# A change to a kernel

A Trainium2 kernel in Tile. Each change is traced through the code before it is run; then its result is given, and at the end why.

## The kernel

This version passes the check below. Parts that the changes do not touch are left out, as marked.

~~~python
from contextlib import ExitStack
import concourse.bass as bass
import concourse.tile as tile
from concourse import mybir
from concourse._compat import with_exitstack
F32 = mybir.dt.float32
I32 = mybir.dt.int32
AF = mybir.ActivationFunctionType
OP = mybir.AluOpType
AX = mybir.AxisListType
P = 128
D = 128
H = 2
C = D // H
MSG = 64
TD = 32
ED = TD + MSG
GT = 4
GE = GT * P
LOG_GE = 9
RW = MSG + 3
# ... lines 22 to 34 left out
T = 8
CE = T * P
NN = P // H
NC = 105
EW = ED + 1
MID = P // 2 - 1
BITS = 8
EC = ED + 2 * BITS
FW = 1 + D + EC
# ... lines 44 to 48 left out
def general(ctx: ExitStack, tc: tile.TileContext, x, src, dst, edge_attr_64, edge_weight, node_vec,
            time_w, time_b, conv1, conv2, bn_g, bn_b, out):
    nc = tc.nc
    N = x.shape[0]
    E = src.shape[0]
    NB = -(-N // P)
    NP = NB * P
    NF = N // P
    NR = N - NF * P
    EP = next(p for p in range(P, 0, -1) if E % p == 0)
    EC = E // EP
    G = E // GE + NB
    const = ctx.enter_context(tc.tile_pool(name="const", bufs=1))
    dram = ctx.enter_context(tc.tile_pool(name="dram", bufs=1, space=bass.MemoryType.DRAM))
# ... lines 63 to 72 left out
    ident = const.tile([P, P], F32, name="ident")
    nc.vector.tensor_scalar(ident, jp, 0.0, None, op0=OP.is_equal)
    before = const.tile([P, P], F32, name="before")
    nc.vector.tensor_scalar(before, jp, 0.0, None, op0=OP.is_gt)
    ones = const.tile([P, P], F32, name="ones")
    nc.vector.memset(ones, 1.0)
    row = const.tile([P, 1], F32, name="row")
    nc.gpsimd.iota(row, pattern=[[0, 1]], base=0, channel_multiplier=1, allow_small_or_imprecise_dtypes=True)
    row1 = const.tile([P, 1], F32, name="row1")
    nc.vector.tensor_scalar(row1, row, 1.0, None, op0=OP.add)
    def bcast(name, ap, n):
        t = const.tile([P, n], F32, name=name)
        nc.sync.dma_start(t, bass.AP(tensor=ap.tensor, offset=ap.offset, ap=[[0, P], [1, n]]))
# ... lines 86 to 92 left out
    dsti = op.tile([EP, EC], I32, name="dsti")
    nc.sync.dma_start(dsti, dst.rearrange("(p j) -> p j", j=EC))
    srci = op.tile([EP, EC], I32, name="srci")
    nc.sync.dma_start(srci, src.rearrange("(p j) -> p j", j=EC))
    ew = op.tile([EP, EC], F32, name="ew")
    nc.sync.dma_start(ew, edge_weight.rearrange("(p j) -> p j", j=EC))
# ... lines 99 to 109 left out
    for c, w in ((1, conv1), (2, conv2)):
# ... lines 111 to 114 left out
        for i, m in enumerate("kvs"):
            nc.sync.dma_start(wkvs[:, i, :], w["W" + m])
            b = w["b" + m]
            nc.sync.dma_start(bkvs[:, i, :], bass.AP(tensor=b.tensor, offset=b.offset, ap=[[0, P], [1, D]]))
# ... lines 119 to 124 left out
    tw = bcast("tw", time_w, TD)
    tb = bcast("tb", time_b, TD)
# ... lines 127 to 130 left out
    step = RW * GT * (-(-64 // GT))
    zeros = op.tile([P, step], F32, name="zeros")
    nc.gpsimd.memset(zeros, 0.0)
    for s in range(0, span, step):
        n = min(step, span - s)
        nc.scalar.dma_start(flat[:, s:s + n], zeros[:, :n])
    hi_i = op.tile([EP, EC], I32, name="hi_i")
    nc.vector.tensor_scalar(hi_i, dsti, 7, None, op0=OP.arith_shift_right)
    lo_i = op.tile([EP, EC], I32, name="lo_i")
    nc.vector.tensor_scalar(lo_i, dsti, P - 1, None, op0=OP.bitwise_and)
    hi = op.tile([EP, EC], F32, name="hi")
    nc.vector.tensor_copy(hi, hi_i)
    lo1 = op.tile([EP, EC], F32, name="lo1")
    nc.vector.tensor_scalar(lo1, lo_i, 1.0, None, op0=OP.add)
    srcf = op.tile([EP, EC], F32, name="srcf")
    nc.vector.tensor_copy(srcf, srci)
    with tc.tile_pool(name="ow", bufs=2) as ow, tc.tile_pool(name="ops", bufs=1, space=bass.MemoryType.PSUM) as ops:
        per = op.tile([EP, NB], F32, name="per")
        for b in range(NB):
            oh = ow.tile([EP, EC], F32, name="oh")
            nc.vector.tensor_scalar(oh, hi, float(b), None, op0=OP.is_equal, op1=OP.add, accum_out=per[:, b:b + 1])
# ... lines 152 to 156 left out
        nc.vector.tensor_scalar(ng_i, tot, float(GE - 1), None, op0=OP.add)
# ... lines 158 to 162 left out
        nc.vector.tensor_tensor_scan(sgi, ones[:, :NB], ng, 0.0, OP.mult, OP.add)
# ... lines 164 to 166 left out
        nc.vector.scalar_tensor_tensor(off, sg[:EP], float(GE), pre, op0=OP.mult, op1=OP.add)
# ... lines 168 to 171 left out
        for b in range(NB):
            nc.vector.scalar_tensor_tensor(blk, gi, sg[:, b:b + 1], blk, op0=OP.is_ge, op1=OP.add)
        rows = const.tile([P, G], I32, name="rows")
        nc.vector.tensor_scalar(rows, blk, float(P), row, op0=OP.mult, op1=OP.add)
        same = const.tile([P, G], F32, name="same")
# ... lines 177 to 180 left out
        posf = op.tile([EP, EC], F32, name="posf")
        nc.vector.memset(posf, -1.0)
        for b in range(NB):
            oh = ow.tile([EP, EC], F32, name="oh")
            nc.vector.tensor_scalar(oh, hi, float(b), None, op0=OP.is_equal)
            run = ow.tile([EP, EC], F32, name="run")
            nc.vector.tensor_tensor_scan(run, ones[:EP, 0:1].to_broadcast([EP, EC]), oh, off[:, b:b + 1],
                                         OP.mult, OP.add)
            hit = ow.tile([EP, EC], F32, name="hit")
            nc.vector.tensor_mul(hit, run, oh)
            nc.vector.tensor_add(posf, posf, hit)
        pos = op.tile([EP, EC], I32, name="pos")
        nc.vector.tensor_copy(pos, posf)
    skip = const.tile([P, NB, D], F32, name="skip")
    def project(c, b0, n, hT, kv_d, qt_d, work, psum):
        wq, bqs, wkvs, bkvs, _ = wt[c]
# ... lines 197 to 212 left out
    with tc.tile_pool(name="pw", bufs=2) as pw, tc.tile_pool(name="pps", bufs=2, space=bass.MemoryType.PSUM) as pps:
        for b0 in range(0, NB, 4):
            n = min(4, NB - b0)
            pt = pps.tile([P, GE], F32, name="pt")
            for i in range(n):
                nc.tensor.transpose(pt[:, i * P:(i + 1) * P], xall[:, b0 + i, :], ident)
            xt = pw.tile([P, GE], F32, name="xt")
            nc.scalar.copy(xt[:, :n * P], pt[:, :n * P])
            project(1, b0, n, xt[:, :n * P], kv1_d, qt1_d, pw, pps)
    ecols = max(j for j in range(1, 26) if EC % j == 0)
    ea3 = edge_attr_64.rearrange("(p j) d -> p j d", j=EC)
    with tc.tile_pool(name="rw", bufs=3) as rwp:
        for j0 in range(0, EC, ecols):
# ... lines 226 to 231 left out
            for j in range(ecols):
                s = nc.gpsimd.indirect_dma_start(
                    out=rec_d, out_offset=bass.IndirectOffsetOnAxis(ap=pos[:, j0 + j:j0 + j + 1], axis=0),
                    in_=r[:, j, :], in_offset=None)
                tc.declare_no_dep(s.ins, group="records", reason="each edge has a slot of its own")
                tc.add_to_no_dep_group("records", s.ins)
    order.close()
    srcs = const.tile([P, G, GT], I32, name="srcs")
    dloc = const.tile([P, G, GT], F32, name="dloc")
    def encode(r, kv, work):
        def t3(name):
            return work.tile([P, GT, TD], F32, name=name)
        shape = [P, GT, TD]
# ... lines 245 to 250 left out
        nc.vector.tensor_scalar(k, arg, INV_2PI, ROUND, op0=OP.mult, op1=OP.add)
        nc.vector.tensor_scalar(k, k, ROUND, None, op0=OP.subtract)
        for part in (PI_A, PI_B, PI_C):
            nc.vector.scalar_tensor_tensor(arg, k, -part, arg, op0=OP.mult, op1=OP.add)
# ... lines 255 to 258 left out
        for a in COS[-2:0:-1]:
            nc.vector.scalar_tensor_tensor(h, h, a, z, op0=OP.add, op1=OP.mult)
        nc.scalar.activation(r[:, :, :TD], h, AF.Copy, bias=COS[0])
    def conv(c, kv_d, qt_d, agg_d):
        we = wt[c][4]
        w = 2 * D + (c == 1)
        with ExitStack() as cs:
            load = cs.enter_context(tc.tile_pool(name=f"load{c}", bufs=3))
            work = cs.enter_context(tc.tile_pool(name=f"work{c}", bufs=3))
            state = cs.enter_context(tc.tile_pool(name=f"state{c}", bufs=2))
            p_tr = cs.enter_context(tc.tile_pool(name=f"p_tr{c}", bufs=3, space=bass.MemoryType.PSUM))
            p_s = cs.enter_context(tc.tile_pool(name=f"p_s{c}", bufs=2, space=bass.MemoryType.PSUM))
            p_pt = cs.enter_context(tc.tile_pool(name=f"p_pt{c}", bufs=2, space=bass.MemoryType.PSUM))
            p_av = cs.enter_context(tc.tile_pool(name=f"p_av{c}", bufs=1, space=bass.MemoryType.PSUM))
# ... lines 273 to 278 left out
            def front(g):
                rowsg = rows[:, g:g + 1]
                eat = load.tile([ED, GE], F32, name="eat")
                if c == 1:
                    r = load.tile([P, GT, TD + RW], F32, name="r")
                    nc.sync.dma_start(r[:, :, TD:], rec_d[g * GE:(g + 1) * GE, :].rearrange("(t p) d -> p t d", p=P))
                    nc.vector.tensor_copy(srcs[:, g, :], r[:, :, ED + 1])
# ... lines 286 to 288 left out
                qt = load.tile([P, P], F32, name="qt")
                nc.gpsimd.indirect_dma_start(out=qt, out_offset=None, in_=qt_d,
                                             in_offset=bass.IndirectOffsetOnAxis(ap=rowsg, axis=0))
                kv = load.tile([P, GT, w], F32, name="kv")
                for t in range(GT):
                    nc.gpsimd.indirect_dma_start(out=kv[:, t, :], out_offset=None, in_=kv_d,
                                                 in_offset=bass.IndirectOffsetOnAxis(ap=srcs[:, g, t:t + 1], axis=0))
                if c == 1:
                    encode(r, kv, work)
                    pe = p_tr.tile([P, GE], F32, name="pe", tag="tr")
                    for t in range(GT):
                        nc.tensor.transpose(pe[:ED, t * P:(t + 1) * P], r[:, t, :ED], ident)
# ... lines 301 to 309 left out
                for t in range(GT):
                    nc.tensor.transpose(pk[:, t * P:(t + 1) * P], kve[:, t, 0, :], ident)
# ... lines 312 to 314 left out
                for t in range(GT):
                    nc.tensor.transpose(pd[:, t * P:(t + 1) * P], dloc[:, g, t:t + 1].to_broadcast([P, P]), ident)
# ... lines 317 to 319 left out
            def back(g, qt, kve, kt, mask):
                nonlocal m, den, acc
                rowsg = rows[:, g:g + 1]
                s = work.tile([P, H, GE], F32, name="s")
                top = work.tile([P, H], F32, name="top")
                for h in range(H):
                    ps = p_s.tile([P, GE], F32, name="ps")
                    nc.tensor.matmul(ps, qt[h * C:(h + 1) * C, :], kt[h * C:(h + 1) * C, :], start=True, stop=True)
                    nc.vector.tensor_tensor_reduce(s[:, h, :], ps, mask, 1.0, MASKED, OP.add, OP.max,
                                                   top[:, h:h + 1])
                mp = work.tile([P, H], F32, name="mp")
                nc.vector.tensor_scalar(mp, m, same[:, g:g + 1], fresh[:, g:g + 1], op0=OP.mult, op1=OP.add)
# ... lines 332 to 337 left out
                keep = work.tile([P, H], F32, name="keep")
                nc.scalar.activation(keep, drop, AF.Exp)
                nc.vector.tensor_scalar(keep, keep, same[:, g:g + 1], None, op0=OP.mult)
                sums = work.tile([P, H], F32, name="sums")
                pv = p_av.tile([P, H, C], F32, name="pv")
                for h in range(H):
                    nc.scalar.activation(s[:, h, :], s[:, h, :], AF.Exp, bias=neg[:, h:h + 1],
                                         accum_out=sums[:, h:h + 1])
                    pp = p_pt.tile([P, GT, P], F32, name="pp")
                    for t in range(GT):
                        nc.tensor.transpose(pp[:, t, :], s[:, h, t * P:(t + 1) * P], ident)
                    pt = work.tile([P, GT, P], F32, name="pt")
                    nc.scalar.copy(pt, pp)
                    for t in range(GT):
                        nc.tensor.matmul(pv[:, h, :], pt[:, t, :], kve[:, t, 1, h * C:(h + 1) * C],
# ... lines 353 to 355 left out
                nc.vector.tensor_mul(den, old, keep)
# ... lines 357 to 359 left out
                nc.vector.tensor_mul(acc, old, keep[:, :, None].to_broadcast([P, H, C]))
# ... lines 361 to 367 left out
                nc.gpsimd.indirect_dma_start(out=agg_d, out_offset=bass.IndirectOffsetOnAxis(ap=rowsg, axis=0),
                                             in_=res, in_offset=None)
# ... lines 370 to 374 left out
    with ExitStack() as bs:
        one = bs.enter_context(tc.tile_pool(name="bn1", bufs=1))
        pw = bs.enter_context(tc.tile_pool(name="bnw", bufs=2))
        pps = bs.enter_context(tc.tile_pool(name="bnp", bufs=2, space=bass.MemoryType.PSUM))
        hT = one.tile([P, NP], F32, name="hT")
        for b0 in range(0, NB, 4):
# ... lines 381 to 384 left out
            pt = pps.tile([P, GE], F32, name="pt")
            for i in range(n):
                nc.tensor.transpose(pt[:, i * P:(i + 1) * P], a[:, i, :], ident)
            nc.scalar.copy(hT[:, b0 * P:(b0 + n) * P], pt[:, :n * P])
        mu = one.tile([P, 1], F32, name="mu")
        nc.vector.tensor_reduce(mu, hT[:, :N], AX.X, OP.add)
# ... lines 391 to 395 left out
        nc.vector.tensor_scalar(var, var, 1.0 / N, EPS, op0=OP.mult, op1=OP.add)
# ... lines 397 to 401 left out
        for b0 in range(0, NB, 4):
# ... lines 403 to 407 left out
    with tc.tile_pool(name="ln", bufs=2) as ln:
        nb = 7
        for b0 in range(0, NB, nb):
# ... lines 411 to 417 left out
            nc.vector.tensor_reduce(mean, y, AX.X, OP.add)
# ... lines 419 to 423 left out
            nc.vector.tensor_reduce(var, sq, AX.X, OP.add)
            nc.vector.tensor_scalar(var, var, 1.0 / D, EPS, op0=OP.mult, op1=OP.add)
# ... lines 426 to 435 left out
def load_features(nc, pl, mw, x, node_vec):
    N = x.shape[0]
    NF = N // P
    NR = N - NF * P
    xall = pl.xall = pl.hT[:, :NF * D].rearrange("p (b d) -> p b d", d=D)
    pl.cuts = list(zip(range(0, NF, 12), [*range(12, NF, 12), NF]))
    for b0, b1 in pl.cuts:
# ... lines 443 to 450 left out
def pass_features(nc, pl, mw, dram, N):
    NF = pl.xall.shape[1]
    pl.xv_d = dram.tile([N, 1 + D], F32, name="xv_d")
    rows = mw.tile([P, NF, 1 + D], F32, name="fxrows", bufs=1)
    nc.vector.tensor_copy(rows[:, :, 0], pl.times)
    to = pl.xv_d[:NF * P, :].rearrange("(p b) d -> p b d", b=NF)
    for i, (b0, b1) in enumerate(pl.cuts):
        (nc.scalar.copy if i % 2 else nc.vector.tensor_copy)(rows[:, b0:b1, 1:], pl.xall[:, b0:b1])
        nc.sync.dma_start(to[:, b0:b1], rows[:, b0:b1])
        yield
    if N > NF * P:
        nc.sync.dma_start(pl.xv_d[NF * P:N, :], pl.rest[:N - NF * P])
def room(nc, pl, const, c, w, brief=None):
    brief = brief or const
    wq, wk = (brief.tile([P, D], F32, name=f"{name}{c}") for name in ("fwq", "fwk"))
    web, ws = (const.tile([P, D], F32, name=f"{name}{c}") for name in ("fwe", "fws"))
    bq, bk = (const.tile([P, 1], F32, name=f"{name}{c}") for name in ("fbq", "fbk"))
    nc.gpsimd.memset(web[:32], 0.0)
    pl.raw[c] = (wq, wk, web, bq, bk)
    pl.web[c] = web
    pl.ws[c] = ws
    return ((wq, w["Wq"]), (wk, w["Wk"]), (web[P - EW:P - 1], w["We"]), (bq, w["bq"].rearrange("(p a) -> p a", a=1)),
            (bk, w["bk"].rearrange("(p a) -> p a", a=1)), (web[P - 1:], w["bv"].rearrange("(a d) -> a d", a=1)),
# ... lines 474 to 478 left out
def broadcast(nc, const, name, ap, n):
    t = const.tile([P, n], F32, name=name)
    nc.sync.dma_start(t, bass.AP(tensor=ap.tensor, offset=ap.offset, ap=[[0, P], [1, n]]))
    return t
def load_others(nc, pl, const, conv2, bn_g, bn_b):
    for i, (to, ap) in enumerate(pl.later):
        nc.sync.dma_start(to, ap)
        if i % 2:
            yield
    pl.bs2 = broadcast(nc, const, "fbs2", conv2["bs"], D)
    yield
    pl.bng = load_column(nc.sync, const, "fbng", bn_g)
    pl.bnb = load_column(nc.sync, const, "fbnb", bn_b)
    yield
def matrices(nc, pl, c, const, bank, brief=None):
    wq, wk, web, bq, bk = pl.raw[c]
    turned = []
    for i, w in enumerate((wq, wk, web)):
        pt = bank()
        nc.tensor.transpose(pt, w, pl.ident)
        t = (brief or const).tile([P, P], F32, name=f"ftr{c}{i}")
        if i < 2:
            nc.scalar.copy(t, pt)
        else:
            nc.vector.memset(t, 0.0)
            nc.vector.tensor_copy(t[:, :ED], pt[:, P - EW:P - 1])
            nc.vector.tensor_copy(t[:, ED:EW], bk)
        turned.append(t)
        yield
    wqt, wkt, wett = turned
    for i, kt in enumerate((wkt, wett)):
        for h in range(H):
# ... lines 511 to 519 left out
            pl.mats[c].append((a, b))
            yield
    if c == 0:
        pl.mats[c].append((pl.ws[0], pl.bs1))
def codes(nc, pl, const, mw, bank):
# ... lines 525 to 529 left out
    nc.vector.tensor_scalar(cn[:, ED + BITS:EC], bits, 0.0, APART, op0=OP.is_equal, op1=OP.mult)
    pt = bank()
    nc.tensor.transpose(pt, cn, pl.ident)
    pl.code = const.tile([P, P], F32, name="fcode")
    nc.vector.tensor_copy(pl.code, pt)
def tables(nc, pl, c, fT, b0, work, bank):
    o = work.tile([P, GE, H, 3 - c], F32, name="fo", tag="fo", bufs=1)
    for i, (a, b) in enumerate(pl.mats[c]):
# ... lines 538 to 543 left out
        else:
            nc.vector.scalar_tensor_tensor(
                o[:, :, i - H, 1].rearrange("p (b n) -> p b n", n=P), pg.rearrange("p (b n) -> p b n", n=P), b,
                pl.code[:, None, :].to_broadcast([P, GE // P, P]), op0=OP.add, op1=OP.add)
        if i == len(pl.mats[c]) - 1:
            nc.scalar.dma_start(pl.tab_d[c][:, b0 * GE:(b0 + 1) * GE], o)
        yield
def turn_features(nc, pl, mp, N):
    xT, xall = pl.xT, pl.xall
    NF = xall.shape[1]
    nc.vector.memset(xT[:, N:], 0.0)
    lanes = xT[:, :NF * P].rearrange("d (p b) -> d b p", b=NF)
    for b0 in range(0, NF, 4):
        n = min(4, NF - b0)
        px = mp.tile([P, 4, P], F32, name="fpx")
        for i in range(n):
            nc.tensor.transpose(px[:, i], xall[:, b0 + i], pl.ident)
        eng = nc.scalar.copy if b0 // 4 % 2 else nc.vector.tensor_copy
        eng(lanes[:, b0:b0 + n], px[:, :n])
    if N > NF * P:
        px = mp.tile([P, 4, P], F32, name="fpx")
        nc.tensor.transpose(px[:, 0], pl.rest[:, 1:], pl.ident)
        nc.vector.tensor_copy(xT[:, NF * P:N], px[:, 0, :N - NF * P])
@with_exitstack
def ordered(ctx: ExitStack, tc: tile.TileContext, pl, x, dst, edge_attr_64, conv2, bn_g, bn_b, out):
    nc = tc.nc
    N = x.shape[0]
    E = dst.shape[0]
    NP = pl.NP
    hT = pl.hT
    ident, wv, web, tw, tb = pl.ident, pl.wv, pl.web, pl.tw, pl.tb
    const = ctx.enter_context(tc.tile_pool(name="fconst", bufs=1))
    dram = ctx.enter_context(tc.tile_pool(name="fdram", bufs=1, space=bass.MemoryType.DRAM))
    h_d = dram.tile([N, D], F32, name="h_d")
    hn_d = dram.tile([N, D], F32, name="hn_d")
    at_round = [0]
    stats = const.tile([P, -(-N // GE), 6], F32, name="fstats")
    res_d = dram.tile([NP, D], F32, name="res_d")
    enc_d = dram.tile([NC, P, T * TD], F32, name="enc_d")
    et_d = dram.tile([NC, EC, CE], F32, name="et_d")
    xT = pl.xT = const.tile([P, NP], F32, name="fxT")
    def first(k):
        return max(0, N - NN * (NC - k)), min(N - 1 if k == NC - 1 else N - NN, NN * k)
    base = N - 2 * NN
    tail_d = dram.tile([3 * NN, D], F32, name="tail_d")
    qpi = const.tile([P, 1], F32, name="qpi")
# ... lines 590 to 596 stand in the diff
        work = cs.enter_context(tc.tile_pool(name=f"fwork{c}", bufs=2))
        small = cs.enter_context(tc.tile_pool(name=f"fsmall{c}", bufs=3))
        lnp = cs.enter_context(tc.tile_pool(name="fln", bufs=2)) if c else None
        p_tr = cs.enter_context(tc.tile_pool(name=f"fp_tr{c}", bufs=3, space=bass.MemoryType.PSUM))
        p_s = cs.enter_context(tc.tile_pool(name=f"fp_s{c}", bufs=3, space=bass.MemoryType.PSUM))
        p_a = cs.enter_context(tc.tile_pool(name=f"fp_a{c}", bufs=1, space=bass.MemoryType.PSUM))
        p_o = cs.enter_context(tc.tile_pool(name=f"fp_o{c}", bufs=1, space=bass.MemoryType.PSUM))
        pl.bank = lambda: p_tr.tile([P, GE], F32, name="fpg", tag="tr")
        together = mybir.DependencyInfo(mybir.DependencyClass.Sync, mybir.DependencyReason.DATA)
        ets = [pl.xT[:EC, i * CE:(i + 1) * CE] for i in range(AHEAD + 2)]
        ch = {}
        norm = [None, None, None]
        done = []
        def fetch(k):
            s = ch[k] = Plan()
# ... lines 612 to 617 stand in the diff
            if c:
                nc.vector.memset(f[:, :, D + EW:1 + D + EW], 1.0)
            else:
                bits = small.tile([P, T, BITS], I32, name="fbits")
                nc.vector.tensor_tensor(bits, pl.dsts[:, :, k:k + 1].to_broadcast([P, T, BITS]),
                                        pl.bitm[:, None, :].to_broadcast([P, T, BITS]), OP.bitwise_and)
                nc.vector.tensor_scalar(f[:, :, D + EW:D + EW + BITS], bits, 0.0, None, op0=OP.is_equal)
                nc.vector.tensor_copy(f[:, :, D + EW + BITS:], bits)
            s.tab = load.tile([P, NN * H, 3 - c], F32, name="ftab")
            nc.sync.dma_start(s.tab, pl.tab_d[c][:, bass.ds(s.nb, NN)].rearrange("p n h w -> p (n h) w"))
            if c:
                s.z = load.tile([P, T, TD], F32, name="fz", bufs=AHEAD)
                nc.sync.dma_start(s.z, enc_d[k].rearrange("p (t d) -> p t d", d=TD))
                s.et = ets[k % len(ets)]
# ... lines 632 to 648 stand in the diff
            args.append(k)
            rel = work.tile([P, T], F32, name="frel")
            turn = work.tile(shape, F32, name="fturns", bufs=1)
            nc.vector.tensor_sub(rel, s.f[:, :, 0], pl.ew[:, :, k])
            nc.vector.tensor_mul(arg, rel[:, :, None].to_broadcast(shape), tw[:, None, :].to_broadcast(shape))
            nc.vector.tensor_add(arg, arg, tb[:, None, :].to_broadcast(shape))
            nc.vector.tensor_scalar(turn, arg, INV_2PI, 0.25, op0=OP.mult, op1=OP.add)
            nc.vector.tensor_scalar(turn, turn, ROUND, ROUND, op0=OP.add, op1=OP.subtract)
            for part in (PI_A, PI_B, PI_C):
                nc.vector.scalar_tensor_tensor(arg, turn, -part, arg, op0=OP.mult, op1=OP.add)
            nc.vector.tensor_scalar(arg, arg, -3 * HALF_PI, HALF_PI, op0=OP.max, op1=OP.min)
        def sine():
            arg, *of = args
            args.clear()
            z = work.tile([P, 2, T, TD], F32, name="fzs")
            nc.scalar.activation(z[:, :len(of)], arg[:, :len(of)], AF.Sin, bias=qpi)
            turned.extend((k, z[:, i]) for i, k in enumerate(of))
        def settle(k):
            s = ch[k]
            nc.vector.tensor_copy(s.f[:, :, 1 + D + TD:D + EW], s.msg)
        def place():
            for k, z in turned:
                nc.vector.tensor_copy(ch[k].f[:, :, 1 + D:1 + D + TD], z)
                nc.sync.dma_start(enc_d[k].rearrange("p (t d) -> p t d", d=TD), z)
            turned.clear()
        def turn_in(k, u):
            s = ch[k]
            if u == 0:
# ... lines 677 to 688 stand in the diff
                nc.scalar.copy(s.ft[:, u * GE:(u + 1) * GE], px)
            if c:
# ... lines 691 to 697 stand in the diff
        def score(k, u):
            s = ch[k]
            if u == 0:
                s.ps = []
# ... lines 702 to 709 stand in the diff
            for u in range(2):
                nc.vector.tensor_reduce(low[:, u:u + 1], s.ps[u], AX.X, OP.min)
            s.bias = small.tile([P, 1], F32, name="fm")
            nc.vector.tensor_scalar(s.bias, low[:, 0:1], HIGHEST, low[:, 1:2], op0=OP.min, op1=OP.min)
        def weigh(k):
            s = ch[k]
            s.s = work.tile([P, CE], F32, name="fs")
            for u in range(2):
                nc.scalar.activation(s.s[:, u * GE:(u + 1) * GE], s.ps[u], AF.Exp, bias=s.bias, scale=-1.0)
        def turn_weights(k):
            s = ch[k]
            s.pt = work.tile([P, CE], F32, name="fpt")
            for u in range(2):
# ... lines 723 to 735 stand in the diff
            nc.vector.tensor_scalar(inv, s.pa[:, D + ED:], 1e-30, None, op0=OP.max)
            nc.vector.reciprocal(inv, inv)
            s.a = small.tile([P, D + EW], F32, name="fa")
            nc.vector.tensor_scalar(s.a, s.pa, inv, None, op0=OP.mult)
        def normalise(k):
            rows = ch[k].f[:, :, 1:1 + D]
            for i, op in enumerate((OP.mult, OP.add)):
                nc.vector.tensor_tensor(rows, rows, pl.spread[:, None, i].to_broadcast([P, T, D]), op)
            nc.vector.tensor_scalar(rows, rows, 0.0, None, op0=OP.max)
        def finish_turn(k):
            s = ch[k]
            s.po = p_o.tile([P, 2, P], F32, name="fpo")
            nc.tensor.transpose(s.po[:, 0], s.a[:, :D], ident)
            nc.tensor.transpose(s.po[:, 1], s.a[:, EW:], ident)
            s.at = small.tile([P, 2, P], F32, name="fat")
            nc.vector.tensor_copy(s.at, s.po)
        def apply(k):
            s = ch[k]
# ... lines 754 to 766 stand in the diff
            if c == 0:
                res = small.tile([P, NN], F32, name="fres")
                heads = po[:, 0].rearrange("p (n h) -> p n h", h=H)
                for h in range(H):
                    r = slice(h * C, (h + 1) * C)
                    nc.vector.tensor_add(res[r], heads[r, :, h], s.tab[r, ::H, 2])
                nc.sync.dma_start(hT[:, bass.ds(s.nb, NN)], res)
                return
            k0 = max(i for i in STARTS if i <= k)
            g = k - k0
            n = next(i for i in (*STARTS, NC) if i > k) - k0
            if g == 0:
                norm[:] = [lnp.tile([NN, LG, D], F32, name="fy"), lnp.tile([NN, LG], F32, name="fvar"), []]
            y, var, where = norm
            where.append(s.nb)
            res = small.tile([NN, D], F32, name="fres")
            mean = small.tile([NN, 1], F32, name="fmean")
            nc.vector.scalar_tensor_tensor(res, po[:NN, 0], 1.0, s.r, op0=OP.mult, op1=OP.add, accum_out=mean)
            nc.vector.tensor_scalar(mean, mean, -1.0 / D, None, op0=OP.mult)
            nc.vector.tensor_scalar(y[:, g], res, mean, None, op0=OP.add)
            sq = small.tile([NN, D], F32, name="fsq")
            nc.scalar.activation(sq, y[:, g], AF.Square, accum_out=var[:, g:g + 1])
            if g == n - 1:
                nc.vector.tensor_scalar(var[:, :n], var[:, :n], 1.0 / D, EPS, op0=OP.mult, op1=OP.add)
                nc.scalar.activation(var[:, :n], var[:, :n], AF.Sqrt)
                nc.vector.reciprocal(var[:, :n], var[:, :n])
                for i, at_ in enumerate(where):
                    done.append((k0 + i, at_, y[:, i], var[:, i:i + 1]))
        def store(j, at, rows, scale):
            o = small.tile([NN, D], F32, name="fout")
            nc.scalar.activation(o, rows, AF.Copy, scale=scale)
            if j < NC - 1:
                nc.sync.dma_start(out[bass.ds(at, NN), :], o)
            if j > NC - 3:
                nc.sync.dma_start(tail_d[bass.ds(at - base, NN), :], o)
        def pull(gen, n):
            for _ in range(n):
                next(gen, None)
        with cs, tc.manual_schedule():
            for k in range(-AHEAD, NC + 3):
                def on(j):
# ... lines 808 to 816 stand in the diff
                    turn_weights(k - 1)
                place()
                if on(k - 2):
                    divide(k - 2)
                if on(k):
                    score(k, 1)
                if on(k):
                    lowest(k)
                if on(k - 2):
                    finish_turn(k - 2)
                if on(k + 1):
                    turn_in(k + 1, 0)
                if on(k - 1):
                    gather_sums(k - 1)
                if on(k):
                    weigh(k)
                if on(k + 1):
                    turn_in(k + 1, 1)
                if on(k - 2):
                    apply(k - 2)
                if on(k + 2):
                    settle(k + 2)
                for j in (k + 2,) if k < SINGLE else (k + 2, k + 3) if k == SINGLE else (k + 3,):
                    if c == 0 and on(j):
# ... lines 841 to 846 stand in the diff
                if on(k - 2):
                    finish(k - 2)
                if len(args) == 3 or args and k == NC - 4:
                    sine()
                if c and on(k):
                    if k < RAW:
                        normalise(k)
                    nc.vector.tensor_copy(ch[k].f[:, :, 1 + D:1 + D + TD], ch[k].z)
                for _ in range(min(len(done), 2 if k > NC - 12 else 1)):
                    store(*done.pop(0))
            at_round[0] = 2 * NC
            for _ in extra:
                pass
            for rows in done:
                store(*rows)
    NT = NP // GE
    with tc.tile_pool(name="fpw", bufs=2) as pw:
        with tc.tile_pool(name="ftp", bufs=3, space=bass.MemoryType.PSUM) as mp, tc.manual_schedule():
            turn_features(nc, pl, mp, N)
        def pass_rows(b0):
            r0 = b0 * GE
            n = min(GE, N - r0)
            rows = turned_rows(b0)
            nc.vector.bn_stats(stats[:, b0], hT[:, r0:r0 + n])
            yield
            put_rows(h_d, b0, rows)
            yield
        def turned_rows(b0):
            r0 = b0 * GE
            n = -(-min(GE, N - r0) // P)
            pt = pl.bank().rearrange("p (b d) -> p b d", d=P)
            for i in range(n):
                nc.tensor.transpose(pt[:, i], hT[:, r0 + i * P:r0 + (i + 1) * P], ident)
            rows = pw.tile([P, GE // P, P], F32, name="fhr", tag="rows", bufs=3)
            nc.vector.tensor_copy(rows[:, :n], pt[:, :n])
            return rows
        def put_rows(to, b0, rows):
            r0 = b0 * GE
            n = min(GE, N - r0)
            full = n // P
            if full:
                nc.sync.dma_start(to[r0:r0 + full * P, :].rearrange("(b p) d -> p b d", p=P), rows[:, :full])
            left = n - full * P
            for a, b in ((0, left // 16 * 16), (left // 16 * 16, left)):
                if a < b:
                    nc.sync.dma_start(to[r0 + full * P + a:r0 + full * P + b, :], rows[a:b, full])
        def rest():
# ... lines 894 to 897 left out
            for b0 in range(1, NT):
                yield from tables(nc, pl, 0, xT[:, b0 * GE:(b0 + 1) * GE], b0, pw, lambda: pl.bank())
                for _ in range(2):
                    next(others, None)
                    yield
            yield from others
            for b0 in range(-(-N // GE)):
                while at_round[0] < 3 + max(k for k in range(NC) if first(k)[0] < (b0 + 1) * GE):
                    yield
                yield from pass_rows(b0)
        conv(0, rest())
        moments = const.tile([P, 2], F32, name="fmom")
        nc.vector.bn_aggr(moments, stats)
        std = const.tile([P, 1], F32, name="fstd")
        nc.vector.tensor_scalar(std, moments[:, 1:], EPS, None, op0=OP.add)
        nc.scalar.activation(std, std, AF.Sqrt)
        scale = pl.scale = const.tile([P, 1], F32, name="fscale")
        nc.vector.reciprocal(scale, std)
        nc.vector.tensor_mul(scale, scale, pl.bng)
        shift = pl.shift = const.tile([P, 1], F32, name="fshift")
        nc.vector.tensor_mul(shift, scale, moments[:, 0:1])
        nc.vector.tensor_sub(shift, pl.bnb, shift)
        def residual(b0):
            r0 = b0 * GE
            xr = pw.tile([P, 4, D], F32, name="fxr", tag="rows", bufs=3)
            n = min(GE, N - r0)
            full = n // P
            if full:
                nc.scalar.dma_start(xr[:, :full], x[r0:r0 + full * P, :].rearrange("(b p) d -> p b d", p=P))
            if full < 4:
                nc.vector.memset(xr[:, full:], 0.0)
                nc.scalar.dma_start(xr[:n - full * P, full], x[r0 + full * P:N, :])
            yield
            pg = pl.bank().rearrange("p (b d) -> p b d", d=D)
            for i in range(4):
                nc.tensor.matmul(pg[:, i], hT[:, r0 + i * P:r0 + (i + 1) * P], pl.ws[1], start=True, stop=True)
            nc.vector.tensor_add(xr, xr, pg)
            nc.vector.tensor_add(xr, xr, pl.bs2[:, None, :].to_broadcast([P, 4, D]))
            nc.scalar.dma_start(res_d[r0:r0 + GE, :].rearrange("(b p) d -> p b d", p=P), xr)
        def block(b0):
            res = residual(b0)
            next(res)
            yield from tables(nc, pl, 1, hT[:, b0 * GE:(b0 + 1) * GE], b0, pw, lambda: pl.bank())
            next(res, None)
            yield
# ... lines 943 to 952 stand in the diff
            relu(0)
            for _ in block(0):
                pass
            diag = const.tile([P, 2, P], F32, name="fdiag")
            spread = pl.spread = const.tile([P, 2, P], F32, name="fspread")
            pb = pp.tile([P, 2, P], F32, name="fpb", bufs=1)
            for i, col in enumerate((scale, shift)):
                nc.vector.tensor_scalar(diag[:, i], ident, col, None, op0=OP.mult)
                nc.tensor.matmul(pb[:, i], pl.ones, diag[:, i], start=True, stop=True)
            nc.vector.tensor_copy(spread, pb)
        def rest():
            for b0 in range(1, NT):
                yield from block(b0)
                yield
                yield
        conv(1, rest(), first_blocks)
    nc.sync.dma_start(out[N - NN:N, :], tail_d[NN:2 * NN, :])
@with_exitstack
def tile_gnn_resnorm(ctx: ExitStack, tc: tile.TileContext, x, src, dst, edge_attr_64, edge_weight, node_vec,
                     time_w, time_b, conv1, conv2, bn_g, bn_b, out):
    nc = tc.nc
    N = x.shape[0]
    E = src.shape[0]
    step = -(-E // NC)
    keep = ctx.enter_context(tc.tile_pool(name="keep", bufs=1))
    made = ctx.enter_context(tc.tile_pool(name="made", bufs=1, space=bass.MemoryType.DRAM))
    nbs = keep.tile([1, NC], I32, name="nbs")
    sls = keep.tile([1, NC], I32, name="sls")
    oki = keep.tile([1, 1], I32, name="oki")
    got = Plan()
    with tc.tile_pool(name="plan", bufs=1) as pl, tc.tile_pool(name="planw", bufs=2) as mw, \
            tc.tile_pool(name="planp", bufs=2, space=bass.MemoryType.PSUM) as pp, tc.manual_schedule():
        R = NC - 1
        win = pl.tile([R, P], I32, name="win")
        for r0, r1 in ((0, R // 16 * 16), (R // 16 * 16, R)):
            nc.sync.dma_start(win[r0:r1], bass.AP(tensor=dst.tensor, offset=dst.offset + step * (r0 + 1) - MID,
                                                  ap=[[step, r1 - r0], [1, P]]))
        NP = got.NP = -(-(N + NN) // GE) * GE
        got.hT = keep.tile([P, NP], F32, name="fhT")
        nc.gpsimd.memset(got.hT[:, N:], 0.0)
        got.rest = keep.tile([P, 1 + D], F32, name="fxrest")
        got.raw, got.web, got.ws, got.mats = {}, {}, {}, ([], [])
        got.tab_d = [made.tile([P, NP, H, 3 - c], F32, name=f"tab{c}_d") for c in (0, 1)]
        x0 = pl.tile([P, GE // P, D], F32, name="fx0")
        for i, (to, ap) in enumerate(room(nc, got, keep, 0, conv1, pl)):
            nc.scalar.dma_start(to, ap)
            if i == 1:
                nc.scalar.dma_start(x0, x[:GE, :].rearrange("(b p) d -> p b d", p=P))
        got.bs1 = load_column(nc.scalar, keep, "fbs1", conv1["bs"])
# ... lines 1002 to 1004 left out
        nc.sync.dma_start(alld[:, :ww], bass.AP(tensor=dst.tensor, offset=dst.offset, ap=[[ws_, P], [1, ww]]))
        load_features(nc, got, mw, x, node_vec)
        got.wv = [keep.tile([P, D], F32, name=f"fwv{c}") for c in (0, 1)]
        got.later = [*room(nc, got, keep, 1, conv2), (got.wv[1], conv2["Wv"])]
# ... lines 1009 to 1011 left out
        nc.gpsimd.iota(tau_i, pattern=[[0, 1]], base=step, channel_multiplier=step)
        lane_i = pl.tile([P, 1], I32, name="lane_i")
        nc.gpsimd.iota(lane_i, pattern=[[0, 1]], base=0, channel_multiplier=1)
        ident = got.ident = keep.tile([P, P], F32, name="fident")
        nc.vector.tensor_scalar(ident, jpp, 0.0, None, op0=OP.is_equal)
        nxt = pl.tile([P, NC], F32, name="nxt")
        nc.vector.tensor_scalar(nxt, jpp[:, :NC], 1.0, None, op0=OP.is_equal)
        ones = got.ones = keep.tile([P, P], F32, name="pones")
# ... lines 1020 to 1023 left out
        bitm = got.bitm = keep.tile([P, BITS], I32, name="fbitm")
# ... lines 1025 to 1032 left out
        for i, w in enumerate((slice(0, MID + 1), slice(MID, P))):
            nc.vector.tensor_scalar(eqw[:, w], winf[:, w], winf[:, MID:MID + 1], None, op0=OP.is_equal, op1=OP.add,
                                    accum_out=cnt[:, i:i + 1])
        edge = pl.tile([R, 2], F32, name="edge")
        nc.vector.tensor_scalar(edge[:, 0:1], cnt[:, 0:1], -1.0, 1.0, op0=OP.mult, op1=OP.add)
        nc.vector.tensor_copy(edge[:, 1:], cnt[:, 1:])
        nc.vector.tensor_tensor(edge, edge, tau_i[:R].to_broadcast([R, 2]), OP.add)
# ... lines 1040 to 1043 left out
        both = pp.tile([P, 3, NC], F32, name="both", tag="fpx")
# ... lines 1045 to 1051 left out
        for i, (since, n) in enumerate(((up, NN), (down_, NN - 1))):
            nc.vector.scalar_tensor_tensor(reach[:, i, 1:], since[:, :NC - 1], float(CE), up[:, 1:], op0=OP.add,
                                           op1=OP.is_ge)
            nc.vector.scalar_tensor_tensor(near[:, i, 1:], node[:, :NC - 1], float(n), node[:, 1:], op0=OP.add,
# ... lines 1056 to 1059 left out
        nc.vector.tensor_tensor_scan(later, reach[:, 0], reach[:, 1], 0.0, OP.mult, OP.add)
# ... lines 1061 to 1063 left out
        NR = -(-NC // 16) * 16
        slots = pl.tile([1, NR], F32, name="slots")
        nc.vector.memset(slots, 0.0)
        nc.vector.tensor_scalar(slots[:, :NC], ends[:, 1, :NC], float(E - CE), None, op0=OP.min)
        pi = pp.tile([P, 1], F32, name="pi", tag="one", bufs=1)
        at = pl.tile([P, 1], I32, name="at")
        nc.tensor.matmul(pi[:NR], slots, ones[0:1, 0:1], start=True, stop=True)
        nc.vector.tensor_copy(at[:NR], pi[:NR])
        flats = []
        for flat, dtype in ((src, I32), (dst, I32), (edge_weight, F32)):
            t = pl.tile([NR, T, P], dtype, name=f"rows{len(flats)}")
            nc.gpsimd.indirect_dma_start(
                out=t.rearrange("c t p -> c (t p)"), out_offset=None, in_=flat.rearrange("(e a) -> e a", a=1),
                in_offset=bass.IndirectOffsetOnAxis(ap=at[:NR], axis=0))
            flats.append(t)
# ... lines 1079 to 1081 left out
        def bank():
            return pp.tile([P, P], F32, name="fpt")
        def wide():
            return pp.tile([P, GE], F32, name="fpx")
        span = pl.tile([1, 2, NC], F32, name="span")
        nc.vector.tensor_sub(span, ends[:, :, 1:], ends[:, :, :NC])
        nc.vector.tensor_scalar(span[:, 0], span[:, 0], float(NN), None, op0=OP.is_gt)
        nc.vector.tensor_scalar(span[:, 1], span[:, 1], float(CE), None, op0=OP.is_gt)
        bad = pl.tile([1, 4], F32, name="bad")
        nc.vector.tensor_scalar(bad[:, 3:], ends[:, 0, NC - 2:NC - 1], N - NN + 0.5, None, op0=OP.is_gt)
        nc.vector.tensor_reduce(bad[:, 0:1], span, AX.XY, OP.add)
# ... lines 1093 to 1095 left out
        nc.vector.tensor_reduce(bad[:, 2:3], two, AX.X, OP.add)
        passed = pass_features(nc, got, mw, made, N)
        next(passed)
        srcs = got.srcs = keep.tile([P, T, NC], I32, name="fsrcs")
        ew = got.ew = keep.tile([P, T, NC], F32, name="few")
        dsts = got.dsts = keep.tile([P, T, NC], I32, name="fdsts")
        def columns(t, to):
            if t.dtype != F32:
                f = mw.tile([NC, T, P], F32, name="rowf")
                nc.vector.tensor_copy(f, t[:NC])
                t = f
            t = t.rearrange("c t p -> c (t p)").rearrange("c (p t) -> c t p", t=T)
            for t0 in range(0, T, 4):
                pt = pp.tile([P, 4, NC], F32, name="fpx")
                for i in range(4):
                    nc.tensor.transpose(pt[:, i], t[:NC, t0 + i], ident[:NC, :NC])
                nc.vector.tensor_copy(to[:, t0:t0 + 4], pt)
        for _ in matrices(nc, got, 0, keep, bank, pl):
            pass
        codes(nc, got, keep, mw, bank)
        pt = wide()
        for i in range(GE // P):
            nc.tensor.transpose(pt[:, i * P:(i + 1) * P], x0[:, i], ident)
        xT0 = pl.tile([P, GE], F32, name="fxT0")
        nc.vector.tensor_copy(xT0, pt)
# ... lines 1121 to 1123 left out
        nc.vector.tensor_reduce(worst, down, AX.X, OP.add)
# ... lines 1125 to 1136 left out
        for _ in first_table:
            pass
        columns(flats[0], srcs)
        for _ in passed:
            pass
        got.tw = broadcast(nc, keep, "ftw", time_w, TD)
        got.tb = broadcast(nc, keep, "ftb", time_b, TD)
        nc.sync.dma_start(got.wv[0], conv1["Wv"])
        pb = pp.tile([1, 1], F32, name="pb", tag="one", bufs=1)
# ... lines 1146 to 1148 left out
        nc.vector.tensor_reduce(tot, bad, AX.X, OP.add)
# ... lines 1150 to 1180 left out
~~~

## The check

Each version is built for the chip and then run in the instruction-level simulator with its race detector on. The run must end, and the outputs must be finite and agree with the reference within bounds. A version can fail by a data race, a semaphore race, a deadlock, NaN or inf, wrong values, a read of memory that it has not written, or a refusal by the build. The simulator fills memory that was never written with NaN and refuses most reads of bytes that still belong to an earlier tile. Tile gives a tile its slot at its first write; tiles of one tag take their slots in the order in which the code first writes them, while other ready work may be reordered; a deadlock over slots is found when the kernel is built.

## Change 1, to the kernel above

~~~diff
--- before.py
+++ after.py
@@ -590,7 +590,8 @@
     nc.vector.memset(qpi, HALF_PI)
     AHEAD = 4
     SINGLE = 40
-    RAW = 3
+    RAW = 6
+    WIDEN = range(SINGLE - 4, SINGLE)
     def conv(c, extra, first_blocks=None):
         cs = ExitStack()
         load = cs.enter_context(tc.tile_pool(name=f"fload{c}", bufs=AHEAD + 2))
@@ -612,6 +613,7 @@
             lo, hi = first(k)
             s.nb = nc.sync.value_load(pl.nbs[0:1, k:k + 1], min_val=lo, max_val=hi)
             sl = nc.sync.value_load(pl.sls[0:1, k:k + 1], min_val=0, max_val=E - CE)
+            s.rows = []
             s.f = f = load.tile([P, T, FW], F32, name="ff")
             s.msg = load.tile([P, T, MSG], F32, name="fmsg", bufs=3)
             nc.sync.dma_start(s.msg, edge_attr_64[bass.ds(sl, CE), :].rearrange("(p t) d -> p t d", t=T))
@@ -632,17 +634,25 @@
                 nc.sync.dma_start(s.et, et_d[k])
                 s.r = load.tile([NN, D], F32, name="fr", bufs=AHEAD + 3)
                 nc.sync.dma_start(s.r, res_d[bass.ds(s.nb, NN), :])
-        def gather(k):
-            f = ch[k].f
-            ch[k].rows = [
-                nc.gpsimd.indirect_dma_start(
-                    out=f[:, t, (1 if c else 0):1 + D], out_offset=None, in_=(h_d if k < RAW else hn_d) if c else pl.xv_d,
-                    in_offset=bass.IndirectOffsetOnAxis(ap=pl.srcs[:, t, k:k + 1], axis=0))
-                for t in range(T)]
+        queue = [(k, t) for k in range(NC) for t in range(T)]
+        allowed = [-1, False]
+        def gather(step):
+            k, t = queue.pop(0)
+            row = nc.gpsimd.indirect_dma_start(
+                out=ch[k].f[:, t, (1 if c else 0):1 + D], out_offset=None,
+                in_=(h_d if k < RAW else hn_d) if c else pl.xv_d,
+                in_offset=bass.IndirectOffsetOnAxis(ap=pl.srcs[:, t, k:k + 1], axis=0))
+            if step is not None:
+                tc.add_manual_dep(row.ins, step.ins.name, together, reason="gathers keep to the pace of the chunks")
+            ch[k].rows.append(row)
+        def tick(step, extra=False):
+            if queue and queue[0][0] <= allowed[0] and (allowed[1] or not extra):
+                gather(step)
         shape = [P, T, TD]
         args, turned = [], []
         def encode(k):
             s = ch[k]
+            assert len(s.rows) == T
             if not args:
                 args.append(work.tile([P, 2, T, TD], F32, name="farg"))
             arg = args[0][:, len(args) - 1]
@@ -677,12 +687,14 @@
                 s.ft = work.tile([P, CE], F32, name="fft")
                 if c == 0:
                     s.et = work.tile([EC, CE], F32, name="fet")
+            assert u or len(s.rows) == T
             px = p_tr.tile([P, GE], F32, name="fpx", tag="tr")
             for t in range(4):
                 turn = nc.tensor.transpose(px[:, t * P:(t + 1) * P], s.f[:, u * 4 + t, 1:1 + D], ident)
                 for row in s.rows:
                     tc.add_manual_dep(turn.ins, row.ins.name, together, reason="all rows of a chunk are awaited at once")
                 s.rows = []
+            tick(turn, u == 1)
             if c and k < RAW:
                 nc.scalar.activation(s.ft[:, u * GE:(u + 1) * GE], px, AF.Relu, bias=pl.shift, scale=pl.scale)
             else:
@@ -691,7 +703,8 @@
                 return
             pe = p_tr.tile([P, GE], F32, name="fpe", tag="tr")
             for t in range(4):
-                nc.tensor.transpose(pe[:EC, t * P:(t + 1) * P], s.f[:, u * 4 + t, 1 + D:], ident)
+                turn = nc.tensor.transpose(pe[:EC, t * P:(t + 1) * P], s.f[:, u * 4 + t, 1 + D:], ident)
+            tick(turn, True)
             nc.scalar.copy(s.et[:, u * GE:(u + 1) * GE], pe[:EC])
             if u:
                 nc.sync.dma_start(et_d[k], s.et)
@@ -702,8 +715,8 @@
             ps = p_s.tile([P, GE], F32, name="fps")
             s.ps.append(ps)
             w = slice(u * GE, (u + 1) * GE)
-            nc.tensor.matmul(ps, s.tab[:, :, 0], s.ft[:, w], start=True, stop=False)
-            nc.tensor.matmul(ps, s.tab[:EC, :, 1], s.et[:, w], start=False, stop=True)
+            tick(nc.tensor.matmul(ps, s.tab[:, :, 0], s.ft[:, w], start=True, stop=False))
+            tick(nc.tensor.matmul(ps, s.tab[:EC, :, 1], s.et[:, w], start=False, stop=True), True)
         def lowest(k):
             s = ch[k]
             low = small.tile([P, 2], F32, name="flow")
@@ -723,13 +736,17 @@
                 pp = p_tr.tile([P, GE], F32, name="fppt", tag="tr")
                 for t in range(4):
                     at = u * GE + t * P
-                    nc.tensor.transpose(pp[:, t * P:(t + 1) * P], s.s[:, at:at + P], ident)
+                    turn = nc.tensor.transpose(pp[:, t * P:(t + 1) * P], s.s[:, at:at + P], ident)
+                tick(turn, u == 1)
                 nc.scalar.copy(s.pt[:, u * GE:(u + 1) * GE], pp)
         def gather_sums(k):
             s = ch[k]
             s.pa = p_a.tile([P, D + EW], F32, name="fpa")
             for t in range(T):
-                nc.tensor.matmul(s.pa, s.pt[:, t * P:(t + 1) * P], s.f[:, t, 1:1 + D + EW], start=t == 0, stop=t == T - 1)
+                add = nc.tensor.matmul(s.pa, s.pt[:, t * P:(t + 1) * P], s.f[:, t, 1:1 + D + EW], start=t == 0,
+                                       stop=t == T - 1)
+                if t in (1, 4, 7):
+                    tick(add)
         def divide(k):
             s = ch[k]
             inv = small.tile([P, 1], F32, name="finv")
@@ -754,13 +771,14 @@
             po, at = s.po, s.at
             if c == 0:
                 nc.tensor.matmul(po[:, 0], wv[c], at[:, 0], start=True, stop=False)
-                nc.tensor.matmul(po[:, 0], web[c], at[:, 1], start=False, stop=True)
+                tick(nc.tensor.matmul(po[:, 0], web[c], at[:, 1], start=False, stop=True))
                 return
             at = at.rearrange("p i (n h) -> p i n h", h=H)
             for h in range(H):
                 r = slice(h * C, (h + 1) * C)
                 nc.tensor.matmul(po[:NN, 0, r], at[:, 0, :, h], wv[c][:, r], start=True, stop=False)
-                nc.tensor.matmul(po[:NN, 0, r], at[:, 1, :, h], web[c][:, r], start=False, stop=True)
+                last = nc.tensor.matmul(po[:NN, 0, r], at[:, 1, :, h], web[c][:, r], start=False, stop=True)
+            tick(last)
         def finish(k):
             s = ch.pop(k)
             po = s.po
@@ -808,9 +826,11 @@
                     return 0 <= j < NC
                 if on(k + AHEAD):
                     fetch(k + AHEAD)
-                    gather(k + AHEAD)
-                if k == -AHEAD and c:
-                    first_blocks()
+                if k == -3:
+                    for _ in range(T + T // 2 if c else 2 * T):
+                        gather(None)
+                wider = c == 0 and k >= WIDEN[0]
+                allowed[:] = k + (4 if wider else 3), k < 4 or wider and k in WIDEN
                 if on(k):
                     score(k, 0)
                 if on(k - 1):
@@ -841,6 +861,8 @@
                         encode(j)
                         if j < SINGLE + 3:
                             sine()
+                if c and k in range(3):
+                    first_blocks(k)
                 if k >= 0:
                     at_round[0] = k
                     pull(extra, 2 if k < 4 or k > 96 else 1)
@@ -943,10 +965,10 @@
         def relu(b0):
             r = slice(b0 * GE, (b0 + 1) * GE)
             nc.scalar.activation(hT[:, r], hT[:, r], AF.Relu, bias=shift, scale=scale)
-        def first_blocks():
-            for b0 in range(1, NT):
+        def first_blocks(k):
+            for b0 in range(4 * k + 1, 4 * k + 5):
                 relu(b0)
-            for b0 in range(-(-N // GE)):
+            for b0 in range(4 * k + (k > 0), 4 * k + 5):
                 put_rows(hn_d, b0, turned_rows(b0))
         with tc.tile_pool(name="fpp2", bufs=3, space=bass.MemoryType.PSUM) as pp, tc.manual_schedule():
             pl.bank = lambda: pp.tile([P, GE], F32, name="fpg")
~~~

### Trace

1. Hunks in order.
   - `RAW` goes 3 to 6; `WIDEN = range(36, 40)`.
   - `fetch` adds `s.rows = []`.
   - `gather(k)` becomes a queue of (k, t), one indirect DMA per `tick`, with a Sync dependency on a TensorE step.
   - `encode` and `turn_in` gain asserts.
   - Ticks go into `turn_in`, `score`, `turn_weights`, `gather_sums` and `apply`.
   - The main loop does 16 gathers (c=0) or 12 (c=1) at k=-3 and sets `allowed`.
   - `first_blocks(k)` runs at k=0,1,2 instead of once at k=-4. It touches `hT`, `hn_d`, tag "rows" (bufs=3) and PSUM tag "tr".
   - No new tile, pool or tag.

2. Ticks per full step. Normal: `score` 2, `turn_weights` 1 (u=0), `turn_in` 1 (u=0), `gather_sums` 3 (t=1,4,7), `apply` 1, so 8. Extra: `score` 2, `turn_weights` 1, `turn_in` 1, and for c=0 the two `fpe` ticks: 4 for c=1, 6 for c=0. Eight normal ticks equal T, so a steady step moves exactly one chunk.

3. Does a chunk have 8 rows before its asserts when c=0?
   - k=-4 fetches 0 and k=-3 fetches 1, then 16 gathers fill chunks 0 and 1. k=-2: `encode(0)` has 8.
   - k=-1: allowed is 2 with extras. `turn_in(0)` ticks four times: (2,0) to (2,3). `encode(1)` has 8.
   - k=0: `score` gives (2,4) to (2,7), `turn_in(1)` gives (3,0) to (3,3). `encode(2)` has 8.
   - k=1: two scores and `turn_weights(0)` give six, reaching (4,1). `turn_in(2)` and `gather_sums(0)` finish chunk 4, and (5,0) is refused by allowed=4. k=2 and k=3 fill chunks 5 and 6.
   - k=4: allowed 7, no extras, 8 ticks, chunk 7 complete after `apply(2)`.

   The asserts hold here.

4. The widening. At k=36, `allowed` is 40 with extras: 14 ticks do chunk 39 and (40,0) to (40,5). At k=37 ten remain up to 41 and 14 ticks exist. k=38 completes 42, k=39 completes 43. At k=40 `encode(42)` and `encode(43)` both find 8 rows. From k=41, `encode(k+3)` needs a chunk finished at step k-1. `s.rows` is cleared only by `turn_in(k+1)`, always later than that chunk's `encode`. The last chunk, 104, is gathered at k=100 and encoded at 101.

5. c=1 start.
   - Chunks 0 and (1,0) to (1,3) at k=-3.
   - k=-1: `turn_in(0)` gives (1,4), (1,5).
   - k=0: `score(0,0)` gives (1,6), (1,7); `score(0,1)` gives (2,0), (2,1). `turn_in(1,0)` finds 8, then ticks to (2,3).
   - k=1: `score(1,0)` and `turn_weights(0)` finish chunk 2, the other score gives (3,0), (3,1). `turn_in(2,0)` passes. The step ends at (3,6).
   - k=2: eleven ticks plus... the count is `score` 4, `turn_weights` 2, `turn_in` 2, `gather_sums` 3, `apply` 1, so 12: (3,7) to (5,2). `turn_in(3,0)` finds 8.
   - k=3: 12 more, to (6,6). k=4: 8, to (7,6). The one-row lag stays: (104,7) is issued at the first tick of k=102, and `turn_in(104,0)` stands in k=103.

   Nothing is left in the queue.

6. Does a tick gather into a chunk that is not fetched? `allowed[0]` never exceeds k+4, and `fetch(k + AHEAD)` opens step k. For c=1 the bound is k+3. `ch[j]` is popped in `finish` at step j+2, long after. `ff` has 6 slots: f(k+4) replaces f(k-2), whose last read, `gather_sums(k-2)`, was written in step k-1. Closed.

7. Could the new dependencies make a cycle? `add_manual_dep(turn.ins, row.ins.name, ...)` already makes the transpose await the row; the new call makes the row await `step`. The step is always written before the gather, and rows awaited by `turn_in` are older still. All edges point backward in the written order, which `manual_schedule` keeps. `step` is the matmul or transpose itself, so completion is what is signalled, as the Trainium skill's PSUM page requires of a producing instruction. No cycle.

8. Data order on `f`. `encode` reads `s.f[:, :, 0]`, column 0 being written by the c=0 gathers; all eight are now written in program order before it, as the assert enforces, so the read is a tracked one. `settle` writes columns from 1+D+TD and the z copy from 1+D; gathers write at most to 1+D. Disjoint. A later gather of another chunk hits another slot.

9. `RAW = 6`. Chunks 0 to 5 read `h_d`; `turn_in` applies Relu with shift and scale for k<6, and `normalise(k)` does the same to the rows for k<6, at step k, before `gather_sums(k)` in step k+1 and after `turn_in(k)` in step k-1. Values are consistent. Chunk 6 is first gathered at k=3 (step 5), from `hn_d`. The `put_rows` calls stand in steps 0 to 2, so every write precedes every read in tracing order and Tile's edges await the DMAs.

10. Do the blocks cover everything? relu: 1-4, 5-8, 9-12. put: 0-4, 5-8, 9-12. That is 13 blocks exactly. N is not printed as a number; other constants (cuts of 12 blocks, `nb = 7`, `ecols` up to 25) fit N near 6250, giving NT = ceil(6314/512) = 13 and ceil(6250/512) = 13. NC*NN = 6720 also bounds N. The last block has 106 rows, `full` 0, pieces 96 and 10, as before. With 13 blocks no empty or missing range appears.

11. `hT` order. `rest()` pulls `block(1)` first at k=0, after `first_blocks(0)` has relu'd 1-4. A block takes about seven pulls, so block 5 comes well after k=1. No block reads an unrelu'd column, and none is relu'd twice. Table writes versus `fetch` keep their old pull schedule.

12. Slots of tag "rows", bufs=3. `residual(1)` writes `xr` at the first pull of k=0 and finishes on its fifth pull, at k=2, after `first_blocks(1)` and `first_blocks(2)` have written eight `fhr` tiles. Can that lock? One slot stays held by `xr`; `fhr` of blocks 5 and 6 take the other two. Block 7 needs a slot: the release of block 5 depends only on its own copy and `put_rows` DMAs, already written. Slots come from a free pool, so block 7 takes that slot. Only a strict rotation would point it at `xr`, whose last readers are written later, and that would lock. The printed text describes a free pool, so this closes with some risk.

13. PSUM. `turned_rows` calls `pl.bank()`, which `conv` sets to tag "tr" of `p_tr`; each bank is copied out at once, and no "tr" tile is open at the new call site. Pools still sum to 3+3+1+1 = 8 banks. `fo` (bufs=1) is open across the call, but `first_blocks` never asks for it.

14. Weighing. Row counts, fetch order, RAW against `hn_d`, and relu order all hold in the traced trips. The riskiest new access is the `fhr` allocation while `xr(1)` is open; `put_rows(hn_d, b0, turned_rows(b0))` releases each tile within the call, leaving two slots cycling. Forecast: the check is passed, the remaining doubt being a slot deadlock.

Verdict before the run: it passes the check (chance of passing: 80 in 100).

### Result

The version deadlocked.

~~~text
DeadlockException: Deadlock detected!
Tile fhr_16596 (needed by I-16597, InstTensorCopy from kernel.py::903) is waiting for a slot of tag 'rows' of pool 'fpw' (bufs=3); all of that tag's slots are held by fhr_16572, fhr_16580, fhr_16588.
Tile fpg_16613 (needed by I-16614, InstMatmult from kernel.py::539) is waiting for a slot of tag 'tr' of pool 'fp_tr1' (bufs=3); all of that tag's slots are held by fpg_16591, fpg_16599, fpg_16610.
Tile fz_16512 (needed by I-16513, InstDMACopy from kernel.py::632) is waiting for a slot of tag 'fz' (without tag= or offset=, a tile's tag is its name) of pool 'fload1' (bufs=4); all of that tag's slots are held by fz_16339, fz_16368, fz_16433, fz_16463.
If the tiles on a line above must be live at the same time, raise bufs= for their tag or give some of them another tag.
  line 1201, in kernel: nc, given = launch_program(inputs)
  line 1194, in launch_program: with tile.TileContext(nc) as tc:
~~~

## Trying a fix

The held `fz` tiles are those of chunks 0 to 3; `fz_16512` is chunk 4's, fetched at k=0. So `first_blocks(0)` is running, and `fhr_16596` is its fourth of five row tiles. Its copy waits on VectorE for a `put_rows` DMA. Those DMAs stand on the sync queue behind chunk 4's `s.z` load, which needs chunk 0's slot. That slot is released by the copy from `ch[0].z`, written later on VectorE than the waiting copy: a cycle. `fpg_16613` is a consequence. Moving `first_blocks(k)` into steps 0 to 2 set this off, and steps 1 and 2 repeat it. The z copy must precede the row copies. Moving it needs no space, unlike a fifth `fz`; delaying `first_blocks` would let `block(1)` read `hT` before its relu.

~~~diff
--- before.py
+++ after.py
@@ -862,4 +862,8 @@
                         if j < SINGLE + 3:
                             sine()
+                if c and on(k):
+                    if k < RAW:
+                        normalise(k)
+                    nc.vector.tensor_copy(ch[k].f[:, :, 1 + D:1 + D + TD], ch[k].z)
                 if c and k in range(3):
                     first_blocks(k)
@@ -871,8 +875,4 @@
                 if len(args) == 3 or args and k == NC - 4:
                     sine()
-                if c and on(k):
-                    if k < RAW:
-                        normalise(k)
-                    nc.vector.tensor_copy(ch[k].f[:, :, 1 + D:1 + D + TD], ch[k].z)
                 for _ in range(min(len(done), 2 if k > NC - 12 else 1)):
                     store(*done.pop(0))
~~~

Chunk k's z copy now stands before the row copies, so the sync queue can pass the load for chunk k+4 and reach every `put_rows` DMA. `normalise(k)` still follows `turn_in(k)` from step k-1 and precedes `gather_sums(k)` in step k+1, so values stay. No tile is added. What remains is `xr` of block 1 holding one of three "rows" slots across two later calls, with two left to cycle; that and unseen races are moderate risks. Chance of passing: 82 in 100.

The patched version passed the check.

The run confirms the patched order in the build and simulator; it was not run on a chip. The patch cures the cycle and keeps every part of the change, but `normalise` and steps after k=2 did not need moving, so the patch changes the written order on VectorE in more places than the cycle requires. "The z copy must precede the row copies" is too strong: a free slot for the `fz` load would also break the cycle.

## Why change 1 failed

On an in-order queue a slot wait also holds back all that is queued behind it. Work moved behind such a wait must not be needed, through its own slots, before the release that the wait is for. The rule comes from the written order that `manual_schedule` keeps. Before the change `first_blocks()` ran at k=-4, with only chunk 0 fetched, so no `fz` load was waiting.

On a chip. The build stops while the instructions are being ordered, so no program exists and nothing reaches a chip.

The trace in hindsight. Step 6 checked the slots of `ff` against `fetch` and wrote "Closed", but never counted `fz`, declared with `bufs=AHEAD` and read after the fetch four chunks ahead.

Step 7 covers the dependencies that the change adds, but not slot waits, and the wait of chunk 4's load for the copy of chunk 0's z points forward.

Step 12 examined the right tag with the wrong holder: `xr` is not first written until the pull after `first_blocks(0)`. It took the release of a block as given because its `put_rows` DMAs were "already written", without asking what stood before them on `nc.sync`. Step 14 repeats that.

Step 13's "each bank is copied out at once" fails too, because that copy needs a "rows" slot. The printed `fetch`, `put_rows`, main loop and bufs values were enough to show the cycle.

To carry over. When a block of work moves in a manually ordered loop, list which instructions ahead of it on its queues still wait for a slot that is released further on. Check then whether the moved work, through its own tag's slots, holds up that release.
